# A change to a kernel

A Trainium2 kernel in raw Bass. Each change is traced through the code before it is run; then its result is given, and at the end why.

## The inputs

From the reference program:

~~~python
kernel_name = 'mk_conv_preact_d1_conv_nchw256_r2_ec796a'
_drawn_inputs = setup_inputs
def setup_inputs(seed: int=0):
    np.random.seed(seed)
    _w = jnp.asarray
    def _rec_inputs():
        import jax
        import jax.numpy as jnp
        _gk = jax.random.key(seed)
        x = -0.0002928 + 1 * jax.random.normal(jax.random.fold_in(_gk, 1), (4, 128, 32, 32), jnp.float32)
        return x
    x = _rec_inputs()
    def _L0_conv_setup():
        import jax, jax.numpy as jnp
        import numpy as np
        THRESHOLD = 10.0
        K = 24
        EPS = 1e-09
        BN_EPS = 1e-05
        key = jax.random.key(seed)
        k0, k1, k2, k3 = jax.random.split(key, 4)
        B, C, H, W = (4, 128, 32, 32)
        x = jax.random.normal(k0, (B, C, H, W), jnp.float32)
        fc_w = jax.random.normal(k1, (C, C), jnp.float32) * (1.0 / np.sqrt(C))
        fc_b = jax.random.normal(k2, (C,), jnp.float32) * 0.01
        dist_w = jax.random.normal(k3, (32, C), jnp.float32) * (1.0 / np.sqrt(C))
        bn_gamma = jnp.ones((C,), jnp.float32)
        bn_beta = jnp.zeros((C,), jnp.float32)
        return {'x': x, 'fc_w': fc_w, 'fc_b': fc_b, 'dist_w': dist_w, 'bn_gamma': bn_gamma, 'bn_beta': bn_beta}
    _L0_conv_all = _L0_conv_setup()
    _L0_conv_in = {k: v for k, v in _L0_conv_all.items() if k in ('fc_w', 'fc_b', 'dist_w', 'bn_gamma', 'bn_beta')}
    del _L0_conv_all
    return {'x': x, 'L0_conv_fc_w': _L0_conv_in['fc_w'], 'L0_conv_fc_b': _L0_conv_in['fc_b'], 'L0_conv_dist_w': _L0_conv_in['dist_w'], 'L0_conv_bn_gamma': _L0_conv_in['bn_gamma'], 'L0_conv_bn_beta': _L0_conv_in['bn_beta']}
def setup_inputs(seed=0):
    import zlib
    import numpy as np
    out = dict(_drawn_inputs(seed))
    spreads = {'L0_conv_bn_gamma': (1.0, 0.2), 'L0_conv_bn_beta': (0.0, 0.1)}
    factors = {}
    for name, (base, spread) in spreads.items():
        noise = np.random.default_rng([zlib.crc32(name.encode()), seed]).standard_normal(out[name].shape)
        drawn = base * np.exp(spread * noise) if base else spread * noise
        out[name] = jnp.asarray(drawn.astype(out[name].dtype))
    for name, factor in factors.items():
        out[name] = (out[name] * factor).astype(out[name].dtype)
    return out
~~~

## The kernel

This version passes the check below. Parts that the changes do not touch are left out, as marked.

~~~python
from contextlib import ExitStack
import concourse.bass as bass
from concourse import mybir
from concourse.alu_op_type import AluOpType as ALU
import numpy as np
ACT = mybir.ActivationFunctionType
AX = mybir.AxisListType
F32 = mybir.dt.float32
BF16 = mybir.dt.bfloat16
I32 = mybir.dt.int32
F32R = mybir.dt.float32r
P = 128
B, C, N, E = 4, 128, 1024, 32
TILES = N // P
ALL = B * TILES
HALF = N // 2
TH = TILES // 2
# ... lines 18 to 25 left out
KEYS = 10
# ... lines 27 to 29 left out
FLAGS = 4
XBUFS = 2
LAG = 3
AHEAD = 4
GROUPS = [(k, k + 1) for k in range(0, ALL - 2, 2)] + [(ALL - 2,), (ALL - 1,)]
# ... lines 35 to 40 left out
SCALE_STEP = {1: 4, 2: 4, 3: 2}
OUT_STEPS = {19: (0, 0), 21: (0, 1), 24: (1, 0), 27: (1, 1)}
# ... lines 43 to 49 stand in the diff
               20: [(1, 4), (1, 5)], 22: [(1, 6), (1, 7)], 26: [(2, 4)], 28: [(2, 5), (2, 6), (2, 7)]}
ACT_WIDENS = {18: [(1, 0)], 19: [(1, 1), (1, 2)], 20: [(1, 3)], 25: [(2, 0), (2, 1)], 26: [(2, 2)], 27: [(2, 3)],
# ... lines 52 to 54 left out
T_BLOCKS = HALF // (C + 1)
T_BANKS = -(-TILES // T_BLOCKS)
ROWS = E + 2
SECOND = P // 2
# ... lines 59 to 67 left out
C_GROUP, C_IDENT, C_SQ, C_LR = 0, P, 2 * P, 3 * P
C_END = C_LR + 4
# ... lines 70 to 73 left out
    for row in (0, SECOND):
# ... lines 75 to 80 left out
def halves():
    return [(h, slice(h * HALF, (h + 1) * HALF)) for h in range(2)]
def build(nc, x, fc_wT, fc_b, dist_wide, gamma, beta, const, norm_rows, inv_rows, out):
    ctx = ExitStack()
    with ctx:
# ... lines 86 to 96 left out
        cst = sb("cst", [P, C_END])
# ... lines 98 to 100 left out
        bias = sb("bias", [P, 1])
# ... lines 102 to 112 left out
        left = sb("left", [P, 2, N])
        right = sb("right", [P, 2, HALF])
# ... lines 115 to 121 left out
        wide = sb("wide", [P, KEYS, N], F32R)
# ... lines 123 to 138 left out
        t32 = sb("t32", [P, N])
# ... lines 140 to 146 stand in the diff
        bn_s = sb("bn_s", [P, 4])
        pg = ps("pg", [P, 2, HALF])
        pt = ps("pt", [P, T_BANKS, HALF])
# ... lines 150 to 158 stand in the diff
        widened = [[sem(f"s_widened{b}_{h}") for h in range(2)] for b in range(B)]
        norm_in = [sem(f"s_norm_in{b}") for b in range(B)]
        ht_in = [sem(f"s_ht_in{t}") for t in range(TILES)]
# ... lines 162 to 168 stand in the diff
        def least_at(g):
            row = g % FLAGS * (P // FLAGS)
            return least[row:row + 1, 0:1]
        def wide_tile(b, t):
            return wide[:, ((B - 1) * TILES + t) % KEYS, :] if b == B - 1 else (wide_a if t < TH else x_wide)[:, t % TH, :]
        def wide_cols(b, a, z, j):
            cols = slice(j * P, (j + 1) * P)
            if b == B - 1:
                first = ((B - 1) * TILES + a) % KEYS
                return wide[:, first:first + z - a, cols]
# ... lines 179 to 185 stand in the diff
            k = b * TILES + t + AHEAD
# ... lines 187 to 199 stand in the diff
        def parts(b):
            return [(0, HALF), (HALF, 3 * HALF // 2), (3 * HALF // 2, N)] if b == B - 1 else [(0, HALF), (HALF, N)]
        def out_bank(b, i):
            a, z = parts(b)[i]
            return (pt if b == B - 1 else po)[:, i, 0:z - a]
# ... lines 205 to 210 left out
        def _(sp):
            sp.dma_start(x_sb[:, 0, 0:HALF], x[0, :, 0:HALF]).then_inc(s["x_in0"], 16)
            sp.dma_start(cst[:, :], const).then_inc(s["const_in"], 16)
            sp.wait_ge(s["x_in0"], 32)
# ... lines 215 to 223 stand in the diff
                             allow_slow_non_contiguous=True).then_inc(norm_in[b], 16)
            def inverse_out(b):
                sp.wait_ge(s["rdv_ready"], b + 1)
                sp.dma_start(inv_rows[b, :].rearrange("(t p) -> p t", p=P), rdv[:, b, :],
                             allow_slow_non_contiguous=True).then_inc(s["rdv_out"], 16)
            def inverse_in(b):
                if b > 1:
                    sp.wait_ge(s["o_used"], 2 * (b - 1))
                sp.wait_ge(s["rdv_out"], 16 * (b + 1))
                sp.dma_start(dvb[:, b % 2, :], inv_rows[b:b + 1, :].to_broadcast([P, N])).then_inc(s["dvb_in"], 16)
            def transpose(b, t):
# ... lines 235 to 245 stand in the diff
                for t in range(TILES):
# ... lines 247 to 258 stand in the diff
            sp.dma_start(x_sb[:, :, :], x[:].rearrange("b c n -> c b n")).then_inc(s["x_back"], 16)
            for i, (b, a, z) in enumerate(SUMS):
                sp.wait_ge(s["summed"], i + 1)
                sp.dma_start(out[b, :, a:z], y[:, b, a:z]).then_inc(s["out_done"], 16)
            sp.wait_ge(s["out_done"], 16 * len(SUMS))
        @block.tensor
        def _(pe):
            group = cst[:, C_GROUP:C_GROUP + P]
            sqsum = cst[:, C_SQ:C_SQ + P]
# ... lines 268 to 270 left out
            def group_variances(k, a, z):
                pe.wait_ge(s["gdm"], k + 1)
                pe.matmul(g_sums[k][:, B:B + z - a], group, gn_q[:, a:z], start=True, stop=True).then_inc(s["gvar"], 1)
# ... lines 274 to 325 stand in the diff
                pe.wait_ge(s["lowered"], 2 * (g + 1))
                if g >= FLAGS:
                    pe.wait_ge(s["flag_read"], g - FLAGS + 1)
                pe.matmul(flags_at(g), filler[:, 0:1], low[:, g % FLAGS, 0:2 * len(GROUPS[g])], start=True,
                          stop=True).then_inc(s["flagged"], 1)
            def scatter(k):
                b, t = divmod(k, TILES)
                if t == 0:
                    pe.wait_ge(s["x_lo"], 2 * (b + 1))
                    if b == 0:
                        pe.wait_ge(s["ones_cols"], 1)
# ... lines 337 to 343 stand in the diff
                    for q in range(PIECES):
                        wide = C + 1 if q == 0 else C
                        mm = pe.matmul(pt[:, j // T_BLOCKS, at:at + wide], lhs, x_cols(b, t, q, wide),
                                       start=(t == 0 and j % T_BLOCKS == 0 and q == 0),
                                       stop=(t == TILES - 1 and q == PIECES - 1), skip_group_check=True)
                mm.then_inc(s["h_used"], 1)
# ... lines 350 to 356 left out
            def gather(b, n):
                for i in range(gathered[b], gathered[b] + n):
                    (part, q), j = gather_order(b)[i // TILES], i % TILES
                    a, z = parts(b)[part]
                    if q == 0 and j == 0:
# ... lines 362 to 372 stand in the diff
                    if last:
                        mm.then_inc(s["o_ready"], 1)
                gathered[b] += n
            def spread_inverse(b):
                pe.wait_ge(s["rdv_ready"], b + 1)
                for h in range(2):
                    pe.wait_ge(s["drained"], 2 * (len(pair) - 1) + h + 1)
                    for i in range(TH):
                        t = h * TH + i
                        mm = pe.matmul(pg[:, h, i * P:(i + 1) * P], rdv[:, b, t:t + 1].to_broadcast([P, P]),
                                       cst[:, C_IDENT:C_IDENT + P], start=True, stop=True, skip_group_check=True)
                    mm.then_inc(s["spread"], 1)
            def keep_busy(n):
                for i in range(n):
                    pe.matmul(pt[:, 1, :], filler[:, 0:P], filler[:, :], start=True, stop=True,
                              skip_group_check=True)
            pe.wait_ge(s["filler_set"], 1)
            keep_busy(12)
            pe.wait_ge(s["const_in"], 16)
            group_means(0, 0, 1)
            keep_busy(2)
# ... lines 394 to 404 stand in the diff
                fill_x(0, h)
            fill_key(0, 3)
            group_means(2, 2, B)
            keep_busy(3)
            for k in range(24):
# ... lines 410 to 415 left out
                for g, step in enumerate(FLAG_STEP):
                    if step == k:
                        flag(g)
                if not last:
                    scatters(k)
# ... lines 421 to 427 stand in the diff
                    group_variances(2, 2, B)
# ... lines 429 to 446 stand in the diff
            gather(2, 8)
            scatter(25)
            flag(13)
            gather(2, 8)
            scatter(26)
            scatter(27)
# ... lines 453 to 460 stand in the diff
            scatter(31)
            spread_inverse(B - 1)
            gather(B - 1, len(parts(B - 1)) * T_PIECES * TILES)
        @block.scalar
        def _(act):
            act.dma_start(x_sb[:, 0, HALF:N], x[0, :, HALF:N]).then_inc(s["x_in0"], 16)
            act.dma_start(dW[:, :], dist_wide).then_inc(s["d_in"], 16)
            act.dma_start(wT[:, :], fc_wT).then_inc(s["w_in"], 16)
            act.dma_start(bias[:, :], fc_b).then_inc(s["w_in"], 16)
# ... lines 470 to 472 left out
            act.activation(warm[:, :], eps_col[:, :], ACT.Sqrt)
# ... lines 474 to 509 stand in the diff
                    act.wait_ge(s["x_lo"], 2 * (b - 1) + h + 1)
                if b >= XBUFS:
# ... lines 512 to 518 stand in the diff
                p = pair["key", b, t]
                k = b * TILES + t
# ... lines 521 to 527 stand in the diff
                act.wait_ge(s["limited"], k + 1)
                if k >= SIGNS:
                    act.wait_ge(s["clipped"], k - SIGNS + 1)
# ... lines 531 to 545 stand in the diff
                               ACT.Copy).then_inc(widened[b][t // TH], 1)
            def spread_copy(b):
                for h, cols in halves():
                    act.wait_ge(s["spread"], h + 1)
# ... lines 550 to 563 stand in the diff
                drain_x(0, h)
            drain_key(0, 3)
            for b in range(B):
                for t in range(TILES):
# ... lines 568 to 578 left out
                    for bb, h in X_DRAINS.get(k, []):
                        drain_x(bb, h)
                    if k + AHEAD < ALL:
                        drain_key((k + AHEAD) // TILES, (k + AHEAD) % TILES)
# ... lines 583 to 592 stand in the diff
            act.wait_ge(s["bn_affine"], 2)
            for b, a, z in SILUS:
                act.activation(y[:, b, a:z], y[:, b, a:z], ACT.Silu, scale=bn_s[:, 2:3],
                               bias=bn_s[:, 3:4]).then_inc(s["silu_done"], 1)
        @block.gpsimd
        def _(pool):
            pool.memset(filler[:, :], 1.0).then_inc(s["filler_set"], 1)
            pool.memset(cwork[:, 1, CHUNKS * 8:CHUNKS * 8 + 8], LAST_IN).then_inc(s["bounded"], 1)
            pool.memset(eps_col[:, :], GN_EPS).then_inc(s["setup"], 1)
            def normalise(b):
                pool.tensor_scalar(xn[:, b, :], x_sb[:, b, :], gn_nm[:, b:b + 1], gn_rs[:, b:b + 1],
                                   ALU.add, ALU.mult).then_inc(s["xn_ready"], 1)
# ... lines 605 to 614 left out
            def x_low(b, h):
                pool.wait_ge(s["x_mid"], 2 * b + h + 1)
                pool.tensor_tensor(x_piece(b, h, 2), x_tiles(x32, h), x_piece(b, h, 1), ALU.subtract)\
# ... lines 618 to 624 stand in the diff
                pool.wait_ge(ht_in[t], 16 * (b + 1))
                if b > 0 and t % TH == 0:
                    pool.wait_ge(s["o_ready"], 2 * (b - 1) + t // TH + 1)
                pool.tensor_copy(wide_tile(b, t).rearrange("p (j n) -> p j n", n=P), HT[:, b % 2, :, t * P:(t + 1) * P])\
                    .then_inc(widened[b][t // TH], 1)
            def residual(b, h):
                pool.wait_ge(s["o_used"], 2 * b + h + 1)
                pool.tensor_tensor(y[:, b, h * HALF:(h + 1) * HALF], prod[:, h, :], xn[:, b, h * HALF:(h + 1) * HALF],
                                   ALU.add).then_inc(s["y_ready"], 1)
            def adjacency(k):
                b, t = divmod(k, TILES)
                g = [k in group for group in GROUPS].index(True)
                if k == GROUPS[g][-1]:
# ... lines 638 to 653 left out
                    pool.tensor_scalar(low[:, g % FLAGS, n:2 * n], cs[:, b, first:t + 1], float(FULL), None, ALU.is_ge)\
                        .then_inc(s["lowered"], 1)
                else:
                    pool.wait_ge(s["signed"], k + 1)
                if k >= HS:
                    pool.wait_ge(s["h_used"], k - HS + 1)
                    pool.wait_ge(ht_in[(k - HS) % TILES], 16 * ((k - HS) // TILES + 1))
                pool.tensor_scalar(H[:, k % HS, :], sign[:, k % SIGNS, :], -1.0, -0.5, ALU.add, ALU.mult)\
                    .then_inc(s["clipped"], 1)
            def self_noise(b):
                pool.wait_ge(norm_in[b], 16)
                if b > 0:
                    pool.wait_ge(s["noise_made"], 3 * b)
                pool.tensor_scalar(vast[:, :], nsq[:, b, :], -SELF_MOST / SELF_NOISE, LOWEST, ALU.is_lt, ALU.mult)\
                    .then_inc(s["noise_made"], 1)
                pool.tensor_scalar(noise[:, b, :], nsq[:, b, :], SELF_NOISE, HIGHEST, ALU.mult, ALU.min)\
# ... lines 670 to 679 stand in the diff
            pool.tensor_copy(ident_b[:, :], cst[:, C_IDENT:C_IDENT + P]).then_inc(s["setup"], 1)
            for b in range(B):
                for t in range(TILES):
# ... lines 683 to 697 left out
                    if b > 0 and t == SCALE_STEP[b] + 1:
                        t_rest(b - 1)
                    for bb, tt in POOL_WIDENS.get(k, []):
                        widen(bb, tt)
                    if b == 2 and t >= TILES - 2:
                        residual(0, t - TILES + 2)
# ... lines 704 to 711 stand in the diff
            def signal(ins):
                chain[0] += 1
                ins.then_inc(s["step"], 1)
                return chain[0]
            def link(ins):
                dve.wait_ge(s["step"], signal(ins))
# ... lines 718 to 726 left out
            def group_scale(k, a, z):
                dve.wait_ge(s["gmean"], k + 1)
                moved = signal(dve.tensor_tensor(gn_dm[:, a:z], gn_mv[:, a:z, 0], g_sums[k][:, 0:z - a], ALU.subtract))
                signal(dve.tensor_scalar(gn_nm[:, a:z], g_sums[k][:, 0:z - a], -1.0, None, ALU.mult))
                dve.wait_ge(s["step"], moved)
                for b in range(a, z):
                    ins = dve.scalar_tensor_tensor(gn_q[:, b:b + 1], gn_dm[:, b:b + 1], gn_dm[:, b:b + 1],
                                                   gn_mv[:, b:b + 1, 1], ALU.mult, ALU.add)
                ins.then_inc(s["gdm"], 1)
# ... lines 736 to 739 left out
            def candidates(k, first, end):
                if k >= ALL:
                    return
                if first == 0:
                    dve.wait_ge(s["drained"], 2 * pair["key", k // TILES, k % TILES] + (1 if k == 0 else 2))
                for c in range(first, end):
                    if k == 0 and c == CHUNKS // 2:
                        dve.wait_ge(s["drained"], 2 * pair["key", 0, 0] + 2)
# ... lines 748 to 750 left out
            def limit(k):
                src = cand[:, k % 2, :, :].rearrange("p c e -> p (c e)")
                dve.wait_ge(s["step"], cand_made[k])
                for r in range(2):
                    found = signal(dve.max(top[:, r, :], src))
                    candidates(k + 1, 4 * r + 2, 4 * r + 4)
                    dve.wait_ge(s["step"], found)
                    replaced = signal(dve.match_replace(cwork[:, r, 0:CHUNKS * 8], top[:, r, :], src, 2 * FIRST_OUT))
                    candidates(k + 1, 4 * r + 4, 4 * r + 6)
# ... lines 760 to 773 stand in the diff
                dve.tensor_reduce(least_at(g), flags_at(g), AX.X, ALU.min).then_inc(s["flag_read"], 1)
            def release(g):
                dve.wait_ge(s["flag_read"], g + 1)
                dve.wait_ge(s["clipped"], GROUPS[g][-1] + 1)
                under = dve.value_load(least_at(g).bitcast(I32))
                with dve.If(under < UNDER_BITS):
                    for k in GROUPS[g]:
# ... lines 781 to 788 stand in the diff
                steps = [0]
# ... lines 790 to 794 left out
                src = keyc
                for r in range(3):
                    then(dve.max(top[:, r, :], src))
                    then(dve.match_replace(work[:, :], top[:, r, :], src, FIRST_OUT))
                    src = work[:, :]
# ... lines 800 to 805 left out
            def scale_t(b):
                dve.wait_ge(s["h_used"], TILES * (b + 1))
                if b > 0:
                    dve.wait_ge(s["t_lo"], 2 * b)
                full = TILES // T_BLOCKS
                for js, banks, n in ((slice(0, full * T_BLOCKS), slice(0, full), T_BLOCKS),
                                     (slice(full * T_BLOCKS, TILES), slice(full, T_BANKS), TILES - full * T_BLOCKS)):
                    cols = pt[:, banks, C:n * (C + 1):C + 1]
# ... lines 814 to 831 stand in the diff
                dve.reciprocal(rdv[:, b, :], rdv[:, b, :]).then_inc(s["rdv_ready"], 1)
            def out_part(b, i):
                a, z = parts(b)[i]
                dve.wait_ge(s["o_ready"], 2 * b + i + 1)
                if b > 0:
                    dve.wait_ge(s["y_ready"], 2 * (b - 1) + a // HALF + 1)
                if b < B - 1:
                    dve.wait_ge(s["dvb_in"], 16 * (b + 1))
                else:
                    dve.wait_ge(s["dvb_made"], a // HALF + 1)
                dve.tensor_tensor(prod[:, a // HALF, a % HALF:a % HALF + z - a],
                                  out_bank(b, i), dvb[:, b % 2, a:z], ALU.mult)\
                    .then_inc(s["o_used"], 1)
            def y_stats(b, h):
                dve.wait_ge(s["y_ready"], 2 * b + h + 1)
                return dve.bn_stats(bn_st[:, 2 * b + h, :], y[:, b, h * HALF:(h + 1) * HALF])
            dve.memset(xp[:, :, :, C:C + 1], 1.0).then_inc(s["ones_cols"], 1)
            dve.wait_ge(s["x_in0"], 32)
            dve.wait_ge(s["step"], group_stats(0, 1))
# ... lines 851 to 854 left out
            for h, cols in halves():
                dve.tensor_scalar(xn[:, 0, cols], x_sb[:, 0, cols], gn_nm[:, 0:1], gn_rs[:, 0:1], ALU.add, ALU.mult)\
                    .then_inc(s["xn0_ready"], 1)
# ... lines 858 to 867 stand in the diff
            candidates(0, 0, CHUNKS)
            dve.wait_ge(s["step"], group_stats(3, B))
            group_moments(2, B)
            dve.wait_ge(s["bounded"], 1)
            candidates(1, 0, 2)
            for b in range(B):
# ... lines 874 to 880 stand in the diff
                    for g in RELEASE[k]:
# ... lines 882 to 884 left out
                    if k in OUT_STEPS:
                        out_part(*OUT_STEPS[k])
                    if b > 0 and t == SCALE_STEP[b]:
                        scale_t(b - 1)
            for g in RELEASE[ALL]:
# ... lines 890 to 902 stand in the diff
                                       xn[:, B - 1, a:z], ALU.add))
# ... lines 904 to 913 left out
            dve.tensor_tensor(bn_s[:, 2:3], bn_s[:, 1:2], gb[:, 0:1], ALU.mult).then_inc(s["bn_affine"], 1)
# ... lines 915 to 944 left out
~~~

## The check

Each version is built for the chip and then run in the instruction-level simulator with its race detector on. The run must end, and the outputs must be finite and agree with the reference within bounds. A version can fail by a data race, a semaphore race, a deadlock, NaN or inf, wrong values, a read of memory that it has not written, or a refusal by the build. The simulator fills memory that was never written with NaN and refuses most reads of bytes that still belong to an earlier tile.

## Change 1, to the kernel above

~~~diff
--- before.py
+++ after.py
@@ -43,7 +43,7 @@
 EMBED = {0: 1, 5: 2, 10: 3}
 SQUARES = {0: 1, 6: 2, 11: 3}
 NORMS = {1: 1, 6: 2, 11: 3}
-OPERANDS = {1: [(1, 0)], 2: [(1, 1)], 7: [(2, 0)], 8: [(2, 1)], 12: [(3, 0)], 13: [(3, 1)]}
+OPERANDS = {1: 1, 7: 2, 12: 3}
 X_MIDDLE = {1: (0, 1), 5: (1, 0), 6: (1, 1), 16: (2, 0), 17: (2, 1), 24: (3, 0), 25: (3, 1)}
 X_LOW = {2: (0, 1), 5: (1, 0), 6: (1, 1), 16: (2, 0), 17: (2, 1), 24: (3, 0), 25: (3, 1)}
 POOL_WIDENS = {8: [(0, 0)], 9: [(0, 1)], 10: [(0, 2)], 11: [(0, 3)], 12: [(0, 4)], 14: [(0, 5)], 15: [(0, 6), (0, 7)],
@@ -140,7 +140,7 @@
         tw = sb("tw", [P, 2, N], F32R)
         dvb = sb("dvb", [P, 2, N])
         prod = sb("prod", [P, 2, HALF])
-        esq = prod[:, 0, :]
+        esq = prod
         bn_st = sb("bn_st", [P, B * 2 + 1, 6])
         bn_mv = sb("bn_mv", [P, 2])
         centre = sb("centre", [P, 2])
@@ -150,9 +150,9 @@
         po = ps("po", [P, 2, HALF])
         misc = ps("misc", [P, HALF])
         names = ("const_in d_in w_in x_in0 x_in1 x_in23 out_done setup ones_cols gstat gmean gdm gvar gsd gscale "
-                 "xn0_ready xn_ready filled drained po_filled po_drained bounded apart_made e_sq n_filled l_made r_made norm_out "
+                 "xn0_ready xn_ready filled drained po_filled po_drained bounded apart_made e_sq n_filled l_made r_made first_made crossed norm_out "
                  "x_hi x_res x_mid "
-                 "x_lo limited signed lowered flagged flag_read clipped noise_made key_used h_ready h_used t_scaled t_hi "
+                 "x_lo limited signed lowered flagged flag_read clipped noise_made settled h_used t_scaled t_hi "
                  "t_lo rdv_ready rdv_out dvb_in spread dvb_made o_ready o_used y_ready step slow_step stats_done bn_sd "
                  "bn_affine silu_done summed filler_set x_back").split()
         s = {n: sem("s_" + n) for n in names}
@@ -162,7 +162,14 @@
         def x_cols(b, t, q, wide=C):
             at = q * C + (q > 0)
             return xp[:, b % XBUFS, t, at:at + wide]
-        T_GROUPS = [[(0, 3), (3, 1)], [(4, 2), (6, 2)]]
+        T_GROUPS = [[[(0, 3), (3, 1)], [(4, 2), (6, 2)]]] * (B - 1) + [[[(0, 3)], [(3, 3)], [(6, 2)]]]
+        def t_blocks(b):
+            return [groups[0][0] for groups in T_GROUPS[b]] + [TILES]
+        def t_parts(b):
+            at = t_blocks(b)
+            return [slice(a * C, z * C) for a, z in zip(at, at[1:])]
+        def t_before(b, j):
+            return sum(a <= j for a in t_blocks(b))
         def flags_at(g):
             row = g % FLAGS * (P // FLAGS)
             return misc[row:row + 1, 0:2 * len(GROUPS[g])]
@@ -179,7 +186,12 @@
             return (wide_a if a < TH else x_wide)[:, a % TH:a % TH + z - a, cols]
         g_sums = [misc, misc, pt[:, 0, :]]
         block = ctx.enter_context(nc.Block())
-        po_pair = {("emb", 0): 0, ("x", 0): 1, ("emb", 1): 2, ("x", 1): 3, ("emb", 2): 4, ("emb", 3): 5}
+        po_fills = [("emb", 0, 0), ("emb", 0, 1), ("x", 0, 0), ("x", 0, 1), ("emb", 1, 0), ("x", 1, 0), ("x", 1, 1),
+                    ("emb", 2, 0), ("emb", 3, 0)]
+        po_at = {f: i for i, f in enumerate(po_fills)}
+        po_x = [image for kind, image, h in po_fills if kind == "x" and h == 0]
+        def po_before(end, h):
+            return 1 + max([-1] + [i for i in range(end) if po_fills[i][2] == h])
         first_pairs = [("key", 0, t) for t in range(AHEAD)]
         def pairs_of_step(b, t):
             got = []
@@ -187,13 +199,13 @@
             if k < ALL:
                 got.append(("key", k // TILES, k % TILES))
             for image, h in X_STEPS.get(b * TILES + t, []):
-                if h == 0 and ("x", image) not in po_pair:
+                if h == 0 and image not in po_x:
                     got.append(("x", image, 0))
             return got
         pair = {f: p for p, f in enumerate(first_pairs + [f for b in range(B) for t in range(TILES)
                                                            for f in pairs_of_step(b, t)])}
         def x_bank(b, h):
-            return (po if ("x", b) in po_pair else pg)[:, h, :]
+            return (po if b in po_x else pg)[:, h, :]
         GATHER = {13: (0, 5), 14: (0, 5), 15: (0, 5), 16: (0, 5), 17: (0, 6), 18: (0, 6),
                   22: (1, 8), 23: (1, 8)}
         RELEASE = {k: [g for g, step in enumerate(SETTLE) if step == k] for k in range(ALL + 1)}
@@ -215,9 +227,17 @@
             sp.dma_start(x_sb[:, 1, :], x[1]).then_inc(s["x_in1"], 16)
             sp.dma_start(x_sb[:, 2:B, :], x[2:B].rearrange("b c n -> c b n")).then_inc(s["x_in23"], 16)
             def norms_out(b):
+                if b == 0:
+                    sp.wait_ge(s["first_made"], 1)
                 sp.wait_ge(s["r_made"], b + 1)
                 sp.dma_start(norm_rows[b, :].rearrange("(h n) -> h n", h=2),
                              right[E:SECOND + E + 1:SECOND, b % 2, :]).then_inc(s["norm_out"], 16)
+            def cross(b):
+                sp.wait_ge(s["l_made"], b + 2)
+                sp.dma_start(left[0:SECOND, b % 2, HALF:N], left[SECOND:P, b % 2, 0:HALF])\
+                    .then_inc(s["crossed"], 16)
+                sp.dma_start(left[SECOND:P, b % 2, HALF:N], left[0:SECOND, b % 2, 0:HALF])\
+                    .then_inc(s["crossed"], 16)
             def norms_in(b):
                 sp.wait_ge(s["norm_out"], 16 * (b + 1))
                 sp.dma_start(nsq[:, b, :], norm_rows[b, :].rearrange("(t p) -> p t", p=P),
@@ -235,11 +255,12 @@
                 k = b * TILES + t
                 if b > 1:
                     sp.wait_ge(widened[b - 2][t // TH], t % TH + 1)
-                sp.wait_ge(s["h_ready"], k + 1)
+                sp.wait_ge(s["settled"], k + 1)
                 sp.dma_start_transpose(HT[:, b % 2, :, t * P:(t + 1) * P], H[:, k % HS, :])\
                     .then_inc(ht_in[t], 16)
             norms_out(0)
             norms_in(0)
+            cross(1)
             norms_out(1)
             norms_in(1)
             for b in range(B):
@@ -247,12 +268,12 @@
                     transpose(b, t)
                     if b > 0 and t == 0:
                         inverse_in(b - 1)
-                    for step, made in OPERANDS.items():
-                        for image, h in made:
-                            if image > 1 and h == 0 and b * TILES + t == step - LAG:
-                                norms_out(image)
-                            if image > 1 and h == 1 and b * TILES + t == step - LAG:
-                                norms_in(image)
+                    for step, image in OPERANDS.items():
+                        if image > 1 and b * TILES + t == step - LAG:
+                            cross(image)
+                            norms_out(image)
+                        if image > 1 and b * TILES + t == step - LAG + 1:
+                            norms_in(image)
                     if t == TILES - 1 and b < B - 1:
                         inverse_out(b)
             sp.wait_ge(s["o_ready"], 2 * (B - 1))
@@ -274,52 +295,61 @@
             def bank_free(p, h):
                 if p > 0:
                     pe.wait_ge(s["drained"], 2 * (p - 1) + h + 1)
-            def po_free(item, h):
-                if po_pair[item] > 0:
-                    pe.wait_ge(s["po_drained"], 2 * (po_pair[item] - 1) + h + 1)
+            def po_free(*fill):
+                n = po_before(po_at[fill], fill[2])
+                if n > 0:
+                    pe.wait_ge(s["po_drained"], n)
             def embed(b):
                 pe.wait_ge(s["d_in"], 16)
                 if b > 0:
                     pe.wait_ge(s["xn_ready"], b)
-                else:
-                    pe.wait_ge(s["xn0_ready"], 2)
-                for h in range(2):
-                    po_free(("emb", b), h)
-                    for row, half in ((0, h), (SECOND, 1 - h)):
+                for h in range(2 if b == 0 else 1):
+                    if b == 0:
+                        pe.wait_ge(s["xn0_ready"], h + 1)
+                    po_free("emb", b, h)
+                    for i, row in enumerate((0, SECOND)):
                         rows = slice(row, row + SECOND)
+                        half = h if b == 0 else i
                         mm = pe.matmul(po[rows, h, :], dW[:, rows], xn[:, b, half * HALF:(half + 1) * HALF], start=True,
                                        stop=False, skip_group_check=True)
                     mm.then_inc(s["po_filled"], 1)
-            def norms(b):
-                pe.wait_ge(s["e_sq"], b + 1)
-                for h in range(2):
-                    for row, half in ((0, h), (SECOND, 1 - h)):
-                        rows = slice(row, row + SECOND)
-                        src = slice(half * SECOND, half * SECOND + E)
-                        mm = pe.matmul(po[rows, h, :], sqsum[src, rows], prod[src, 0, :], start=False, stop=True,
-                                       skip_group_check=True)
-                    mm.then_inc(s["n_filled"], 1)
+            def norms(b, h):
+                pe.wait_ge(s["e_sq"], b + (h if b == 0 else 1) + 1)
+                for row in (0, SECOND):
+                    rows = slice(row, row + SECOND)
+                    src = slice(row, row + E)
+                    mm = pe.matmul(po[rows, h, :], sqsum[src, rows], esq[src, h, :], start=False, stop=True,
+                                   skip_group_check=True)
+                mm.then_inc(s["n_filled"], 1)
             def fill_x(b, h):
                 if b == 0:
                     pe.wait_ge(s["w_in"], 16 * 4)
-                if ("x", b) in po_pair:
-                    po_free(("x", b), h)
+                if b in po_x:
+                    po_free("x", b, h)
                 else:
                     bank_free(pair["x", b, 0], h)
                 for i in range(TH):
                     n = h * HALF + i * P
                     mm = pe.matmul(x_bank(b, h)[:, i * C:(i + 1) * C], xn[:, b, n:n + P], wT[:, :], start=True, stop=True,
                                    skip_group_check=True)
-                mm.then_inc(s["po_filled" if ("x", b) in po_pair else "filled"], 1)
+                mm.then_inc(s["po_filled" if b in po_x else "filled"], 1)
             def fill_key(b, t):
                 p = pair["key", b, t]
-                if t == 0:
+                if b == 0 and t == TH:
+                    pe.wait_ge(s["l_made"], 2)
+                if b > 0 and t == 0:
+                    pe.wait_ge(s["l_made"], b + 2)
+                    pe.wait_ge(s["crossed"], 32 * b)
                     pe.wait_ge(s["r_made"], b + 1)
-                    pe.wait_ge(s["l_made"], 2 * b + 2)
                 for h in range(2):
+                    if b == 0 and t == 0 and h == 0:
+                        pe.wait_ge(s["first_made"], 2)
+                    if b == 0 and t == 0 and h == 1:
+                        pe.wait_ge(s["l_made"], 1)
+                        pe.wait_ge(s["r_made"], 1)
                     bank_free(p, h)
                     rows = slice(h * SECOND, (h + 1) * SECOND)
-                    at = (t * P + h * HALF) % N
+                    at = (t * P + (h * HALF if b > 0 else 0)) % N
                     pe.matmul(pg[:, h, :], left[rows, b % 2, at:at + P], right[rows, b % 2, :],
                               start=True, stop=True).then_inc(s["filled"], 1)
             def flag(g):
@@ -337,7 +367,7 @@
                         pe.wait_ge(s["gsd"], 3)
                     if b > 0:
                         pe.wait_ge(s["t_scaled"], 2 * b)
-                pe.wait_ge(s["h_ready"], k + 1)
+                pe.wait_ge(s["settled"], k + 1)
                 for j in range(TILES):
                     lhs = H[:, k % HS, j * P:(j + 1) * P]
                     at = j % T_BLOCKS * (C + 1)
@@ -362,11 +392,13 @@
                         h = a // HALF
                         pe.wait_ge(widened[b][h], z // P - h * TH)
                     if q == 0 and j == 0 and b == 0:
-                        pe.wait_ge(s["po_drained"], 2 * po_pair["emb", 3] + part + 1)
+                        pe.wait_ge(s["po_drained"], po_before(len(po_fills), part))
                     if q == 0 and j == 0 and 0 < b < B - 1:
                         pe.wait_ge(s["o_used"], 2 * (b - 1) + part + 1)
-                    if part == 0 and j % TH == 0:
-                        pe.wait_ge(s["t_lo" if q else "t_hi"], 2 * b + j // TH + 1)
+                    if part == 0 and q == 0 and j in t_blocks(b):
+                        pe.wait_ge(s["t_hi"], 2 * b + t_before(b, j))
+                    if part == 0 and q == 1 and j % TH == 0:
+                        pe.wait_ge(s["t_lo"], 2 * b + j // TH + 1)
                     last = q == T_PIECES - 1 and j == TILES - 1
                     mm = pe.matmul(out_bank(b, part), tw[:, q, j * C:(j + 1) * C], wide_cols(b, a // P, z // P, j),
                                    start=(j == 0 and q == 0), stop=last, skip_group_check=True)
@@ -394,11 +426,14 @@
             group_variances(0, 0, 1)
             keep_busy(4)
             embed(0)
-            norms(0)
             group_means(1, 1, 2)
-            keep_busy(3)
+            norms(0, 0)
+            keep_busy(2)
+            norms(0, 1)
+            group_variances(1, 1, 2)
+            keep_busy(1)
             fill_key(0, 0)
-            group_variances(1, 1, 2)
+            keep_busy(1)
             fill_key(0, 1)
             fill_key(0, 2)
             for h in range(2):
@@ -421,7 +456,7 @@
                 if k in EMBED:
                     embed(EMBED[k])
                 if k in NORMS:
-                    norms(NORMS[k])
+                    norms(NORMS[k], 0)
                 for bb, h in X_STEPS.get(k, []):
                     fill_x(bb, h)
                 if k == 1:
@@ -429,18 +464,17 @@
                 if k in GATHER:
                     gather(*GATHER[k])
                 keep_busy(FILLERS.get(k, 0))
+            flag(11)
             fill_key(3, 4)
             scatter(19)
             scatter(20)
-            gather(1, 4)
-            flag(11)
-            gather(1, 4)
             fill_key(3, 5)
+            gather(1, 8)
             scatter(21)
-            gather(1, 8)
             flag(12)
             scatter(22)
             scatter(23)
+            gather(1, 8)
             fill_key(3, 6)
             fill_key(3, 7)
             scatter(24)
@@ -453,8 +487,8 @@
             gather(2, 8)
             flag(14)
             gather(2, 8)
+            scatter(28)
             flag(15)
-            scatter(28)
             scatter(29)
             flag(16)
             scatter(30)
@@ -474,36 +508,34 @@
             def group_sd(k, a, z):
                 act.wait_ge(s["gvar"], k + 1)
                 act.activation(gn_sd[:, a:z], g_sums[k][:, B:B + z - a], ACT.Sqrt, bias=eps_col[:, :]).then_inc(s["gsd"], 1)
-            def squares(b):
-                act.wait_ge(s["po_filled"], 2 * po_pair["emb", b] + 1)
-                act.activation(esq, po[:, 0, :], ACT.Square).then_inc(s["e_sq"], 1)
-            def copy_left(b, h):
-                act.wait_ge(s["n_filled"], 2 * b + h + 1)
-                act.activation(left[:, b % 2, h * HALF:(h + 1) * HALF], po[:, h, :], ACT.Identity,
-                               scale=cst[:, C_LR:C_LR + 1], bias=cst[:, C_LR + 1:C_LR + 2]).then_inc(s["l_made"], 1)
-            def copy_right(b):
+            def squares(b, h):
+                act.wait_ge(s["po_filled"], po_at["emb", b, h] + 1)
+                act.activation(esq[:, h, :], po[:, h, :], ACT.Square).then_inc(s["e_sq"], 1)
+            def copy_left(b, h, rows):
+                act.wait_ge(s["n_filled"], b + (h if b == 0 else 1) + 1)
+                act.activation(left[rows, b % 2, h * HALF:(h + 1) * HALF], po[rows, h, :], ACT.Identity,
+                               scale=cst[rows, C_LR:C_LR + 1], bias=cst[rows, C_LR + 1:C_LR + 2]).then_inc(s["l_made"], 1)
+            def copy_right(b, h, rows):
+                act.wait_ge(s["n_filled"], b + 2)
                 if b > 1:
                     act.wait_ge(s["norm_out"], 16 * (b - 1))
-                act.activation(right[:, b % 2, :], po[:, 0, :], ACT.Identity, scale=cst[:, C_LR + 2:C_LR + 3],
-                               bias=cst[:, C_LR + 3:C_LR + 4]).then_inc(s["r_made"], 1)
-            def operands(b, h):
-                copy_left(b, h)
-                if h == 0:
-                    copy_right(b)
-                    act.wait_ge(s["r_made"], b + 1)
-                act.wait_ge(s["l_made"], 2 * b + h + 1)
-                act.sem_inc(s["po_drained"], 1)
-            def first_operands():
-                copy_left(0, 1)
-                act.wait_ge(s["r_made"], 1)
-                copy_left(0, 0)
-                act.wait_ge(s["l_made"], 2)
-                for h in range(2):
+                act.activation(right[rows, b % 2, :], po[rows, h, :], ACT.Identity, scale=cst[rows, C_LR + 2:C_LR + 3],
+                               bias=cst[rows, C_LR + 3:C_LR + 4]).then_inc(s["r_made"], 1)
+            def operands_done(b):
+                act.wait_ge(s["l_made"], b + 2)
+                if b == 0:
+                    act.wait_ge(s["first_made"], 2)
+                act.wait_ge(s["r_made"], b + 1)
+                for h in range(2 if b == 0 else 1):
                     act.sem_inc(s["po_drained"], 1)
+            def operands(b):
+                copy_left(b, 0, slice(0, P))
+                copy_right(b, 0, slice(0, P))
+                operands_done(b)
             def drain_x(b, h):
                 cols = slice(h * HALF, (h + 1) * HALF)
-                if ("x", b) in po_pair:
-                    act.wait_ge(s["po_filled"], 2 * po_pair["x", b] + h + 1)
+                if b in po_x:
+                    act.wait_ge(s["po_filled"], po_at["x", b, h] + 1)
                 else:
                     act.wait_ge(s["filled"], 2 * pair["x", b, 0] + h + 1)
                 if b > 0:
@@ -512,7 +544,7 @@
                     act.wait_ge(s["h_used"], TILES * (b - XBUFS + 1))
                 act.activation(x32[:, cols], x_bank(b, h), ACT.Copy).then_inc(s["x_hi"], 1)
                 act.wait_ge(s["x_hi"], 4 * b + 2 * h + 1)
-                act.sem_inc(s["po_drained" if ("x", b) in po_pair else "drained"], 1)
+                act.sem_inc(s["po_drained" if b in po_x else "drained"], 1)
                 act.activation(x_cols(b, slice(h * TH, (h + 1) * TH), 0),
                                x32[:, cols].rearrange("p (t c) -> p t c", c=C), ACT.Copy).then_inc(s["x_hi"], 1)
             def drain_key(b, t):
@@ -521,7 +553,7 @@
                 for h, cols in halves():
                     act.wait_ge(s["filled"], 2 * p + h + 1)
                     if h == 0 and k >= KEYS:
-                        act.wait_ge(s["key_used"], k - KEYS + 1)
+                        act.wait_ge(s["settled"], k - KEYS + 1)
                     act.activation(key[:, k % KEYS, cols], pg[:, h, :], ACT.Copy).then_inc(s["drained"], 1)
             def mark(k):
                 b, t = divmod(k, TILES)
@@ -531,15 +563,15 @@
                 act.activation(sign[:, k % SIGNS, :], key[:, k % KEYS, :], ACT.Sign, scale=-KEY_SCALE,
                                bias=thr[:, k % THRS, 7:8], accum_out=cs[:, b, t:t + 1]).then_inc(s["signed"], 1)
             def t_high(b):
-                for h, cols in halves():
-                    act.wait_ge(s["t_scaled"], 2 * b + h + 1)
-                    if h == 0 and b > 0:
+                for i, cols in enumerate(t_parts(b)):
+                    act.wait_ge(s["t_scaled"], 2 * b + i + 1)
+                    if i == 0 and b > 0:
                         act.wait_ge(s["o_ready"], 2 * b)
                     act.activation(tw[:, 0, cols], t32[:, cols], ACT.Copy).then_inc(s["t_hi"], 1)
             def widen(b, t):
                 act.wait_ge(ht_in[t], 16 * (b + 1))
                 if b == B - 1:
-                    act.wait_ge(s["key_used"], b * TILES + t + 1)
+                    act.wait_ge(s["settled"], b * TILES + t + 1)
                 elif b > 0 and t % TH == 0:
                     act.wait_ge(s["o_ready"], 2 * (b - 1) + t // TH + 1)
                 act.activation(wide_tile(b, t).rearrange("p (j n) -> p j n", n=P), HT[:, b % 2, :, t * P:(t + 1) * P],
@@ -550,14 +582,18 @@
                     act.activation(dvb[:, b % 2, cols], pg[:, h, :], ACT.Copy).then_inc(s["dvb_made"], 1)
             def begin_image(k):
                 if k in SQUARES:
-                    squares(SQUARES[k])
-                for bb, h in OPERANDS.get(k, []):
-                    operands(bb, h)
+                    squares(SQUARES[k], 0)
+                if k in OPERANDS:
+                    operands(OPERANDS[k])
             group_sd(0, 0, 1)
-            squares(0)
-            first_operands()
+            for h in range(2):
+                squares(0, h)
+            copy_left(0, 0, slice(SECOND, P))
+            copy_right(0, 1, slice(SECOND, P))
+            group_sd(1, 1, 2)
             drain_key(0, 0)
-            group_sd(1, 1, 2)
+            copy_left(0, 1, slice(0, P))
+            operands_done(0)
             drain_key(0, 1)
             drain_key(0, 2)
             for h in range(2):
@@ -583,10 +619,11 @@
                     if k <= 2:
                         begin_image(k)
             mark(ALL - 1)
-            for t in range(TH, TILES - 1):
+            for t in range(TH, TILES - 2):
                 widen(B - 1, t)
             t_high(B - 1)
-            widen(B - 1, TILES - 1)
+            for t in range(TILES - 2, TILES):
+                widen(B - 1, t)
             spread_copy(B - 1)
             act.wait_ge(s["stats_done"], 1)
             act.activation(bn_s[:, 0:1], bn_mv[:, 1:2], ACT.Sqrt, bias=eps_col[:, :]).then_inc(s["bn_sd"], 1)
@@ -618,7 +655,7 @@
                     .then_inc(s["x_lo"], 1)
             def t_rest(b):
                 for h, cols in halves():
-                    pool.wait_ge(s["t_hi"], 2 * b + h + 1)
+                    pool.wait_ge(s["t_hi"], 2 * b + t_before(b, h * TH + TH - 1))
                     pool.tensor_tensor(tw[:, 1, cols], t32[:, cols], tw[:, 0, cols].bitcast(F32), ALU.subtract)\
                         .then_inc(s["t_lo"], 1)
             def widen(b, t):
@@ -670,10 +707,10 @@
                     .then_inc(s["noise_made"], 1)
                 pool.wait_ge(s["noise_made"], 3 * b + 2)
                 pool.tensor_tensor(noise[:, b, :], noise[:, b, :], vast[:, :], ALU.add).then_inc(s["noise_made"], 1)
-            self_noise(0)
             pool.wait_ge(s["gscale"], 2)
             pool.wait_ge(s["x_in1"], 16)
             normalise(1)
+            self_noise(0)
             x_middle(0, 0)
             x_low(0, 0)
             pool.wait_ge(s["const_in"], 16)
@@ -704,8 +741,9 @@
                     if b == 3 and t in (TILES - 3, TILES - 2):
                         residual(1, t - TILES + 3)
             adjacency(ALL - 1)
-            for h in range(2):
-                residual(B - 2, h)
+            residual(B - 2, 0)
+            t_rest(B - 1)
+            residual(B - 2, 1)
         @block.vector
         def _(dve):
             chain = [0]
@@ -760,14 +798,11 @@
                     dve.wait_ge(s["step"], replaced)
                     src = cwork[:, 0, 0:CHUNKS * 8] if r == 0 else cwork[:, 1, :]
                 dve.max(thr[:, k % THRS, :], src).then_inc(s["limited"], 1)
-                if k == ALL - 1:
-                    for h in range(2):
-                        y_stats(0, h)
                 candidates(k + 1, 10, CHUNKS)
                 for g in RELEASE[k]:
                     read_flags(g)
                 if k == ALL - 1:
-                    out_part(B - 2, 0)
+                    y_stats(0, 0)
                 candidates(k + 2, 0, 2)
             def read_flags(g):
                 dve.wait_ge(s["flagged"], g + 1)
@@ -781,8 +816,7 @@
                         pick(k)
                 with dve.Else():
                     dve.nop()
-                dve.sem_inc(s["h_ready"], len(GROUPS[g]))
-                dve.sem_inc(s["key_used"], len(GROUPS[g]))
+                dve.sem_inc(s["settled"], len(GROUPS[g]))
             def pick(k):
                 b, t = divmod(k, TILES)
                 keyc = key[:, k % KEYS, :]
@@ -814,18 +848,13 @@
                     ins = dve.tensor_scalar(rde[:, js].rearrange("p (a n) -> p a n", n=n), cols, DEG_EPS, None, ALU.max)
                 link(ins)
                 link(dve.reciprocal(rde[:, :], rde[:, :]))
-                for h, groups in enumerate(T_GROUPS):
+                for groups in T_GROUPS[b]:
                     for j, n in groups:
                         blocks = pt[:, j // T_BLOCKS, j % T_BLOCKS * (C + 1):(j % T_BLOCKS + n) * (C + 1)]
                         ins = dve.tensor_tensor(t32[:, j * C:(j + n) * C].rearrange("p (j c) -> p j c", c=C),
                                                 blocks.rearrange("p (j c) -> p j c", c=C + 1)[:, :, 0:C],
                                                 rde[:, j:j + n].unsqueeze(2).to_broadcast([P, n, C]), ALU.mult)
                     ins.then_inc(s["t_scaled"], 1)
-            def split_last_t(b):
-                for h, cols in halves():
-                    dve.wait_ge(s["t_hi"], 2 * b + h + 1)
-                    dve.tensor_tensor(tw[:, 1, cols], t32[:, cols], tw[:, 0, cols].bitcast(F32), ALU.subtract)\
-                        .then_inc(s["t_lo"], 1)
             def invert_dv(b):
                 link(dve.tensor_scalar(rdv[:, b, :], cs[:, b, :], -0.5, N / 2, ALU.mult, ALU.add))
                 link(dve.tensor_scalar(rdv[:, b, :], rdv[:, b, :], DEG_EPS, None, ALU.max))
@@ -858,10 +887,11 @@
             dve.wait_ge(s["x_in1"], 16)
             dve.wait_ge(s["step"], group_stats(1, 2))
             group_moments(1, 2)
+            group_scale(1, 1, 2)
             dve.wait_ge(s["n_filled"], 1)
-            dve.tensor_scalar(right[:, 0, :], po[:, 0, :], cst[:, C_LR + 2:C_LR + 3], cst[:, C_LR + 3:C_LR + 4],
-                              ALU.mult, ALU.add).then_inc(s["r_made"], 1)
-            group_scale(1, 1, 2)
+            for to, at in ((right[0:SECOND, 0, :], C_LR + 2), (left[0:SECOND, 0, 0:HALF], C_LR)):
+                dve.tensor_scalar(to, po[0:SECOND, 0, :], cst[0:SECOND, at:at + 1], cst[0:SECOND, at + 1:at + 2],
+                                  ALU.mult, ALU.add).then_inc(s["first_made"], 1)
             dve.wait_ge(s["x_in23"], 16)
             group_stats(2, 3)
             group_inverse(1, 1, 2)
@@ -874,7 +904,7 @@
                 for t in range(TILES):
                     k = b * TILES + t
                     limit(k)
-                    if k == 0:
+                    if k == 1:
                         group_scale(2, 2, B)
                     if k == 3:
                         group_inverse(2, 2, B)
@@ -890,13 +920,14 @@
                 read_flags(g)
                 release(g)
             invert_dv(B - 1)
+            out_part(B - 2, 0)
+            scale_t(B - 1)
             out_part(B - 2, 1)
-            scale_t(B - 1)
-            split_last_t(B - 1)
-            for b in range(1, B - 1):
-                for h in range(2):
-                    y_stats(b, h)
+            for b, h in ((0, 1), (1, 0), (1, 1), (2, 0)):
+                y_stats(b, h)
             for i, (a, z) in enumerate(parts(B - 1)):
+                if i == 1:
+                    y_stats(2, 1)
                 out_part(B - 1, i)
                 dve.wait_ge(s["o_used"], 2 * (B - 1) + i + 1)
                 link(dve.tensor_tensor(y[:, B - 1, a:z], prod[:, a // HALF, a % HALF:a % HALF + z - a],
~~~

### Trace

1. The diff in order, without judgement.
- `OPERANDS` becomes one image per step. `esq` becomes both halves of `prod`.
- Semaphores `first_made`, `crossed` and `settled` appear; `h_ready` and `key_used` go.
- `T_GROUPS` is per image, with three parts for image 3. `t_blocks`, `t_parts` and `t_before` are new.
- `po_pair` becomes the list `po_fills`.
- SP: `norms_out(0)` waits on `first_made`, and `cross(b)` copies `left` between partition halves.
- PE: `embed`, `norms`, `fill_key` and the `gather` waits change, as do the prologue and the tail order.
- ACT: row-sliced `copy_left`/`copy_right`; `t_high` in parts; last widens moved.
- GpSimd: `self_noise(0)` later, `t_rest(B - 1)` added.
- DVE: two `first_made` writes; `group_scale`, `y_stats` and `out_part` moved; `split_last_t` removed.

2. Are the bytes of `left` and `right` for image 0 all written? `embed(0)` now puts half h into both row groups of bank h.
- DVE writes `right[0:64,0]` and `left[0:64,0,0:512]` (`first_made` 1, 2).
- ACT writes `left[64:128,0,0:512]` (`l_made` 1), `right[64:128,0]` from bank 1 (`r_made` 1), then `left[0:128,0,512:1024]` (`l_made` 2).
- `fill_key(0,0)` h=0 waits `first_made` 2; h=1 waits `l_made` 1 and `r_made` 1; `at = t*P`. At t=4 it waits `l_made` 2.

All columns are covered before they are read.

3. Images 1 to 3: bank 0 holds half 0 in rows 0:64 and half 1 in rows 64:128. `cross` puts half 1 into `left[0:64,HALF:N]` and half 0 into `left[64:128,HALF:N]`. For h=1, t=0, `at=512` selects half 0; for t=4, `at=0` selects half 1. Both are correct. `fill_key(b,0)` waits `l_made` b+2, `crossed` 32b and `r_made` b+1, matching the totals.

4. Does DVE collide with ACT on po bank 0? DVE reads partitions 0:64 and ACT reads 64:128. The Trainium skill's PSUM page says different quadrants of one bank run clean. PE `norms(0,1)` and ACT `squares(0,1)` use bank 1. The next writer of bank 0, `fill_x(0,0)`, waits `po_drained` 1, which follows `first_made` 2, `l_made` 2 and `r_made` 1. Closed.

5. Counts of `po`: `po_before(4,0)=3`, `po_before(2,0)=1`, `po_before(3,1)=2`, `po_before(7,0)=6`; for the first gather, 9 and 7. Drains come as 2 for emb 0, then x0, x0, emb1, x1, x1, emb2, emb3: the same sequence. `e_sq` and `n_filled` reach 2 for image 0 and b+2 later, as waited. `norms_out(0)` reads rows 32 (DVE, `first_made` 1) and 96 (ACT, `r_made` 1). Closed.

6. Prologue cycle? PE issues `group_means(1)`, norms, then `group_variances(1)`, which needs `gdm` 2. DVE now runs `group_scale(1)` before its `n_filled` wait, so it is not blocked. ACT's `group_sd(1)` follows `copy_right`, which needs only `n_filled` 2. Then `fill_key(0,0)` needs DVE and ACT work already ahead. `misc` is rewritten by `group_means(1)` only after `xn0_ready` 2, hence after `group_sd(0)`. `operands_done(0)` comes after `drain_key(0,0)`, which does not need it. No cycle.

7. Reuse of `left` slots. `copy_left(2)` waits `n_filled` 4, from PE after image 0's keys; matmuls complete in order. `copy_left(3)` rewrites what `cross(1)` read; PE had waited `crossed` 32 before `norms(3)`. Ordered.

8. Can `cross(3)` meet the wait of `fill_key(2,0)` for `crossed` 64? `norms(3)` is at step 11 and `fill_key(2,0)` at step 12, so `cross(3)` may be issued before that wait passes, and SP never waits on `crossed`. The Trainium skill's DMA page says completions are not FIFO per issuing engine. The check's stance can be tested against the passing code: `inverse_in(1)` at step 16 adds to `dvb_in` with no wait on `o_used`, while `out_part(0,0)` waits for 16 only at step 19. That is the same shape, and it passes. In time, `cross(2)` precedes `cross(3)` by about five steps on one queue. A residual risk, not a certain failure.

9. Last image's T. `t_blocks(3)=[0,3,6,8]`; `gather` waits `t_hi` 7, 8, 9 at j=0, 3, 6. `t_rest(3)` waits 6+2=8 for blocks 0 to 3 and 9 for the rest; for images 0 to 2 the waits are 2b+1, 2b+2. `t_lo` still gets two increments per image. The DVE subtraction moved to GpSimd, with SBUF operands only. GpSimd ends `residual(2,0)`, `t_rest(3)`, `residual(2,1)`; DVE ends `out_part(2,0)`, `scale_t(3)`, `out_part(2,1)`. The first residual needs `o_used` 5, given by the first part; the last needs 6, after `scale_t`. `out_part(3,1)` needs `y_ready` 6. No cycle.

10. `y_stats` calls: (0,0), (0,1), (1,0), (1,1), (2,0), (2,1), each once; with three last parts, nine rows of `bn_st`. `prod` is overwritten only after `y_ready`. Later linked instructions follow the moved statistics.

11. PE tail. `gather` for image 1 still totals 8+8+8+8=32, for image 2 likewise. The fourth comes after `scatter(23)`, and `out_part(1,1)` at step 27 waits `o_ready` 4. The old order put `fill_key(3,6)` after `scatter(23)`, and `limit(28)` needs key 30, so `SETTLE[11]` is at most 27; release precedes `out_part` in an iteration. `flag(11)` now precedes `scatter(19)`: GpSimd's H of key 22 needs `h_used` 23-HS, with 19 scatters done, so HS of at least 4 is needed. HS is left out. `flag(15)` after `scatter(28)` needs group 14 released first; the final loop reads and releases group by group, but `SETTLE` is left out. No printed line closes a cycle.

12. `settled` takes the place of two semaphores incremented side by side, in the same amount. `group_scale(2)` at k=1 waits `gmean` 3, issued before the PE loop; `group_variances(2)` follows `norms(1,0)`, so ACT's `operands(1)` is free. `self_noise(0)` waiting later blocks less.

13. The riskiest new access is the PE read of `left[:, b % 2, HALF:N]`, closed by `pe.wait_ge(s["crossed"], 32 * b)`, with the caveat of step 8. Next come the unseen HS and `SETTLE` for the tail order. Nothing printed fails with certainty, so the forecast is a pass, with a semaphore race or a deadlock as the remaining risks.

Verdict before the run: it passes the check (chance of passing: 69 in 100).

### Result

The version passed the check. It also gave the right result on a Trainium2 chip.

## Why change 1 passed

A near version read memory that it had not written, or went out of bounds:

~~~text
RuntimeError: Attempt to read data for sbuf tensor left (id: 25) accessed memory that's partially uninitialized
~~~

From that version to this one (the hunks that bear on the fault; 4 others are left out):

~~~diff
--- before.py
+++ after.py
@@ -233,7 +235,7 @@
             def cross(b):
                 sp.wait_ge(s["l_made"], b + 2)
-                sp.dma_start(left[0:ROWS, b % 2, HALF:N], left[SECOND:SECOND + ROWS, b % 2, 0:HALF])\
+                sp.dma_start(left[0:SECOND, b % 2, HALF:N], left[SECOND:P, b % 2, 0:HALF])\
                     .then_inc(s["crossed"], 16)
-                sp.dma_start(left[SECOND:SECOND + ROWS, b % 2, HALF:N], left[0:ROWS, b % 2, 0:HALF])\
+                sp.dma_start(left[SECOND:P, b % 2, HALF:N], left[0:SECOND, b % 2, 0:HALF])\
                     .then_inc(s["crossed"], 16)
             def norms_in(b):
~~~

The easiest place to break was the second half of `left` for image 1. `fill_key` gives each matmul 64 partitions, `rows = slice(h * SECOND, (h + 1) * SECOND)`, while only `ROWS = E + 2` = 34 of them carry data. `copy_left(1, 0, ...)` writes `left[:, 1, 0:HALF]` alone, so `cross(1)` is the only printed writer of `left[:, 1, HALF:N]` before image 1's keys read it. Here it copies `left[SECOND:P, ...]` and `left[0:SECOND, ...]`, all 64 partitions each way. Every source partition was written, since `copy_left` covers `slice(0, P)`.

The near version copied `0:ROWS` and `SECOND:SECOND + ROWS`, that is 0:34 and 64:98. Partitions 34:64 and 98:128 of slot 1's second half stayed unwritten, which fits "partially uninitialized" on `left`. The message names no instruction; likely it is `fill_key(1, 0)` with h = 1, where `at` = 512 on partitions 64:128. Image 0 escapes: `copy_left(0, 1, slice(0, P))` writes all of slot 0's second half.

The deciding rule, that a read of unwritten memory fails, comes from the check and the message. Order is held by `pe.wait_ge(s["crossed"], 32 * b)`.

The trace in hindsight. The forecast was right. Step 3 decided it, giving the copied ranges as `left[0:64,HALF:N]` and `left[64:128,HALF:N]`, the full reach of the matmuls; step 13 named that access as riskiest.

Step 10 is false in "`prod` is overwritten only after `y_ready`": `out_part(0, i)` has no such wait, because of `if b > 0`. It overwrites the squares after `o_ready` 1 or 2, which PE signals after `norms(3, 0)`.

The other recounted values hold: `po` waits 3, 1, 2, 6, 9, 7 and `t_hi` waits 7, 8, 9.

Step 11 rested on HS and `SETTLE`, which are left out; the pass settles that no deadlock arises. Step 8's doubt about `crossed` 64 was not reported by the checker; the right result on the chip does not prove that order.

To carry over. When a copy becomes the only writer of part of an operand, compare the partitions it copies with all the partitions the matmul reads, including padding rows, for each buffer slot's first use.
